# A change to a kernel

A Trainium2 kernel in raw Bass. Each change is traced through the code before it is run; then its result is given, and at the end why.

## The inputs

From the reference program:

~~~python
kernel_name = 'mk_adj_resnorm_d4_adj_r2_1fc909'
~~~

The reference program's inputs, by name, type and shape:

~~~text
x: float32 [4096, 256]
adj: float32 [4096, 4096]
L1_gnn_W: float32 [256, 256]
L2_gnn_W1: float32 [256, 128]
L2_gnn_W2: float32 [128, 128]
L2_gnn_W3: float32 [128, 64]
L2_gnn_W4: float32 [64, 128]
L2_gnn_W5: float32 [128, 128]
L2_gnn_W6: float32 [128, 256]
L3_gnn_W: float32 [256, 256]
L3_gnn_b: float32 [256]
~~~

## The kernel

This version passes the check below. Parts that the changes do not touch are left out, as marked.

~~~python
from contextlib import ExitStack
import concourse.bass as bass
from concourse import mybir
ALU = mybir.AluOpType
ACT = mybir.ActivationFunctionType
AX = mybir.AxisListType
F32 = mybir.dt.float32
F16 = mybir.dt.float16
BF16 = mybir.dt.bfloat16
I32 = mybir.dt.int32
P = 128
LN_EPS = 1e-5
NORM_EPS = 1e-12
EPS = 1e-10
CLIP = 1.0 - 1e-7
TOP = 2.0 ** 14
TINY = 2.0 ** -100
EXPONENT = 0x7F800000
NORMED = 2.0 ** 10
SLOTS = 4
KEPT = 3
GK = 8
MOB, G1, G2, G3, G4, G5, G6, NORM = range(8)
NAMES = ["mob", "g1", "g2", "g3", "g4", "g5", "g6", "norm"]
class Chain:
    def __init__(self, eng, sem, base=0):
        self.eng, self.sem, self.base, self.n = eng, sem, base, 0
    def __call__(self, ins):
        ins.then_inc(self.sem, 1)
        self.n += 1
        self.eng.wait_ge(self.sem, self.base + self.n)
def build(nc, x, adj, w_mob, w1, w2, w3, w4, w5, w6, w_norm_t, b_rows, out):
    N, D = x.shape
    T = N // P
    K = N // P
    NG = K // GK
    GROUPS = T // SLOTS
    H = w1.shape[1]
    H2 = w3.shape[1]
    WZ = D + 2
    WIDTH = {MOB: D, G1: H, G2: H, G3: H2, G4: H2, G5: H, G6: H, NORM: D}
    CHUNKS = T // 4
    ctx = ExitStack()
    with ctx:
        def sb(name, shape, dt=F32):
            return ctx.enter_context(nc.sbuf_tensor(name, shape, dt))
        made = {}
        def sem(name):
            if name not in made:
                made[name] = ctx.enter_context(nc.semaphore(name))
            return made[name]
# ... lines 52 to 80 left out
        def at(name, stage, value):
            early = name[:2] == "z_" and name != "z_split" or name == "dve_scales"
            before = ["inc", MOB, G1, NORM, G2, G3, G4, G5, G6] if early else ["inc", *range(8)]
            return sem(name), sum(total(name, s) for s in before[:before.index(stage)]) + value
        CONV_STEPS = {G1: 1, G2: 1, G3: 2, G4: 1, G5: 2, G6: 4}
        pairs_dram = nc.dram_tensor("adj_pairs", [T, P, K * 2 * P], F16, kind="Internal").ap()
        x_dram = nc.dram_tensor("x_rows_out", [GROUPS, P, SLOTS * D], F32, kind="Internal").ap()
        bank = ctx.enter_context(nc.psum_tensor("bank", [P, 8, 512], F32))
        X = sb("X", [P, T, D])
        Z = sb("Z", [P, T, WZ])
        ZP = sb("ZP", [P, T * 2 * WZ], F16)
        TILE = K * 2 * P
        ARENA = 5 * TILE
        arena = sb("arena", [P, ARENA], F16)
        RAW = arena[:, 0:4 * N].bitcast(F32).rearrange("p (b n) -> p b n", b=2)
        ROWS = arena[:, 4 * N:7 * N].rearrange("p (c n) -> p c n", c=3)
        PAIR = arena[:, 7 * N:9 * N].rearrange("p (g k h i) -> p g k h i", g=NG, k=GK, h=2)
        MASK = arena[:, 9 * N:10 * N].rearrange("p (g k i) -> p g k i", g=NG, k=GK)
        STAY = arena[:, 0:T * KEPT * 2 * P].rearrange("p (t k h i) -> p t k h i", k=KEPT, h=2, i=P)
        RING = arena[:, T * KEPT * 2 * P:(T * KEPT + 2 * (K - KEPT)) * 2 * P].rearrange(
            "p (s k h i) -> p s k h i", s=2, h=2, i=P)
        ZB = Z[:, :, :].rearrange("p t f -> p (t f)").bitcast(F16)
        SPARES = [place[:, T * 2 * H:T * 2 * H + T * 2 * P].rearrange("p (t h i) -> p t h i", h=2, i=P)
                  for place in (ZP, ZB)]
        XH = X[:, :, :].rearrange("p t f -> p (t f)").bitcast(F16)
        SPARES += [XH[:, n * T * 2 * P:(n + 1) * T * 2 * P].rearrange("p (t h i) -> p t h i", h=2, i=P)
                   for n in range(2)]
        def kept(stage):
            return KEPT + {MOB: 0, G1: 1, G2: 3, G3: 4, G4: 4, G5: 4, G6: 1, NORM: 1}[stage]
        def streamed(stage, half):
            return (kept(stage), K // 2 + 1) if half == 0 else (K // 2 + 1, K)
        LATE = Z[:, :, :].rearrange("p t f -> p (t f)")[:, T * WZ - (2 * D + H) * (D // P):]
# ... lines 113 to 116 left out
        w4_sb = sb("w4_sb", [H2, H])
# ... lines 118 to 135 left out
        count_parts = sb("count_parts", [P, T, NG])
        count = sb("count", [P, T])
        root_count = sb("root_count", [P, T])
        row_scale = sb("row_scale", [P, T])
        row_inv = sb("row_inv", [P, T])
        row_sum = sb("row_sum", [P, T])
# ... lines 142 to 144 left out
        unscales = sb("unscales", [P, 2, T])
        unscale_norm = sb("unscale_norm", [P, T])
        norm_factor = sb("norm_factor", [P, T])
        inv_degree = sb("inv_degree", [P, T])
        w_tops = sb("w_tops", [P, 11])
        row_top = sb("row_top", [P, 1])
        ones_col = sb("ones_col", [P, 1])
        w_sums = sb("w_sums", [1, 8])
        gains = sb("gains", [1, 8])
        z_factor = sb("z_factor", [P, T])
        gamma1 = sb("gamma1", [P, T])
        deg_root = sb("deg_root", [P, T])
        norm_bound = sb("norm_bound", [P, T])
# ... lines 158 to 163 left out
        stat = sb("stat", [P, 16])
# ... lines 165 to 178 left out
        junk_abs = [y4[:, 2:4, :].rearrange("p s f -> p (s f)").bitcast(BF16),
                    xs4[:, 2:4, :].rearrange("p s f -> p (s f)").bitcast(BF16)]
# ... lines 181 to 184 left out
        USED = (T * KEPT + 2 * (K - KEPT)) * 2 * P
        junk_mob = arena[:, USED:USED + SLOTS * D].bitcast(BF16).rearrange("p (s f) -> p s f", f=D)
        zT = arena[:, USED + SLOTS * D:USED + SLOTS * D + 2 * D].bitcast(F32)
        TURNED = [[bank[:, 3 * u + c, :].bitcast(F16) for c in range(3)] for u in range(2)]
        def turned_pairs(place):
            return place[:, 0:D].bitcast(F16).rearrange("p (h c i) -> p h c i", h=2, i=P)
# ... lines 191 to 193 left out
        def zp_view(stage):
            w = WZ if stage == MOB else (D if stage == "inc" else WIDTH[stage])
            place = ZB if stage in (G1, G3, G5, NORM) else ZP
            return place[:, 0:T * 2 * w].rearrange("p (t h f) -> p t h f", h=2, f=w)
        def unscale_of(stage):
            return unscale_norm if stage == NORM else unscales[:, stage % 2, :]
        block = ctx.enter_context(nc.Block())
        @block.sync
        def _(sp):
            def load_rows(t, b, g):
                sp.dma_start(RAW[:, b, g * GK * P:(g + 1) * GK * P],
                             adj_rows[t, :, g * GK * P:(g + 1) * GK * P]).then_inc(sem(f"raw_in{b}{g}"), 16)
            for g in range(NG):
                load_rows(0, 0, g)
            for c in range(4):
                part = slice(c * T // 4, (c + 1) * T // 4)
                sp.dma_start(X[:, part, :], x_rows[:, part, :]).then_inc(sem(f"x_in{c}"), 16)
            for g in range(NG):
                load_rows(1, 1, g)
            for dst, src in ((wmob_sb[:, :, :], w_mob.rearrange("(c p) f -> p c f", p=P)),
                             (w1_sb[:, :, :], w1.rearrange("(c p) f -> p c f", p=P)),
                             (w2_sb[:, :], w2), (w3_sb[:, :], w3), (w4_sb[:, :], w4), (w5_sb[:, :], w5),
                             (w6_sb[:, :], w6), (wnorm_sb[:, :, :], w_norm_t.rearrange("(c p) f -> p c f", p=P)),
                             (b_sb[:, :], b_rows)):
                sp.dma_start(dst, src).then_inc(sem("weights_in"), 16)
            for g in range(NG):
                sp.wait_ge(sem("rows_split"), g + 1)
                load_rows(2, 0, g)
            def pair_of_tiles(i):
                for b in range(2):
                    t = 2 * i + b
                    for g in range(NG):
                        n = NG * t + g
                        sp.wait_ge(sem("pairs_done"), n + 1)
                        sp.dma_start(pairs_dram[t, :, g * GK * 2 * P:(g + 1) * GK * 2 * P],
                                     PAIR[:, g, :, :, :].rearrange("p k h i -> p (k h i)")).then_inc(
                                         sem(f"pairs_stored{g}"), 16)
                        if not (isinstance(t, int) and t + 3 >= T):
                            sp.wait_ge(sem("rows_split"), n + NG + 1)
                            load_rows(t + 3, 1 - b, g)
            pair_of_tiles(0)
            with sp.Fori(1, T // 2 - 2) as i:
                pair_of_tiles(i)
            pair_of_tiles(T // 2 - 2)
            pair_of_tiles(T // 2 - 1)
            sp.wait_ge(sem("group_used"), NG * T)
            for g in range(NG):
                sp.wait_ge(sem(f"pairs_stored{g}"), 16 * T)
            def load_half(stage, t, s, half):
                a, z = streamed(stage, half)
                sp.dma_start(RING[:, s % 2, a - KEPT:z - KEPT, :, :].rearrange("p k h i -> p (k h i)"),
                             pairs_dram[t, :, a * 2 * P:z * 2 * P]).then_inc(sem(f"ring_in{s % 2}{half}"), 16)
            def load_kept(c):
                tiles = slice(c * T // 4, (c + 1) * T // 4)
                sp.dma_start(STAY[:, tiles, :, :, :].rearrange("p t k h i -> p t (k h i)"),
                             pairs_dram[tiles, :, 0:KEPT * 2 * P].rearrange("t p f -> p t f")).then_inc(
                                 sem("kept_in"), 16)
            load_kept(0)
            for stage in range(8):
                def load_spare(n):
                    sp.dma_start(SPARES[n].rearrange("p t h i -> p t (h i)"),
                                 pairs_dram[:, :, (KEPT + n) * 2 * P:(KEPT + n + 1) * 2 * P].rearrange(
                                     "t p f -> p t f")).then_inc(sem(f"spare_in{n}"), 16)
                def load_x(c):
                    groups = slice(c * GROUPS // 4, (c + 1) * GROUPS // 4)
                    sp.dma_start(X[:, c * T // 4:(c + 1) * T // 4, :].rearrange("p (g s) f -> p g (s f)", s=SLOTS),
                                 x_dram[groups].rearrange("g p f -> p g f")).then_inc(sem(f"x_back{c}"), 16)
# ... lines 261 to 281 left out
                def load_spare_group(n, g):
                    tiles = bass.ds(SLOTS * g, SLOTS)
                    sp.dma_start(SPARES[n][:, tiles, :, :].rearrange("p t h i -> p t (h i)"),
                                 pairs_dram[tiles, :, (KEPT + n) * 2 * P:(KEPT + n + 1) * 2 * P].rearrange(
                                     "t p f -> p t f")).then_inc(sem(f"spare_in{n}"), 16)
                filled = {G1: (1, 2), G2: (3,)}.get(stage, ())
                load_group(0)
                if stage == G1:
                    sp.wait_ge(*at("z_split", G1, T))
                for n in filled:
                    load_spare_group(n, 0)
# ... lines 293 to 297 left out
        def _(pe):
            def turn(dst, src):
                return pe.transpose(dst, src, ident[:, :])
            def turn_max(stage):
                pe.wait_ge(*at("z_max_ready", stage, 1))
                turn(bank[0:1, 7, 0:P], z_max[:, :]).then_inc(sem("z_max_turned"), 1)
            def send_scale(stage):
                pe.wait_ge(*at("z_pair_ready", stage, 1))
                pe.matmul(bank[:, 7, 256:258], ones[0:1, :], z_pair[:, :], start=True, stop=True).then_inc(
                    sem("z_pair_sent"), 1)
            def scale_read(stage):
                pe.wait_ge(*at("z_scale_ready", stage, 1))
            zp0 = zp_view("inc")
            def turn_group(n, g):
                pe.wait_ge(sem("rows_split"), n + 1)
                if not (isinstance(n, int) and n < 2):
                    pe.wait_ge(sem("pairs_done"), n - 1)
                    pe.wait_ge(sem("mask_done"), n - 1)
                for c in range(3):
                    for kk in range(GK):
                        mm = pe.transpose(TURNED[g % 2][c][:, kk * P:(kk + 1) * P],
                                          ROWS[:, c, (g * GK + kk) * P:(g * GK + kk + 1) * P], ident16[:, :])
                mm.then_inc(sem("turned"), 1)
            def multiply_group(t, g):
                n = NG * t + g
                pe.wait_ge(sem("pairs_done"), n + 1)
                pe.wait_ge(sem("mask_done"), n + 1)
                if g == 0 and not (isinstance(t, int) and t == 0):
                    pe.wait_ge(*at("acc_read", "inc", t))
                for kk in range(GK):
# ... lines 328 to 331 left out
                    def mm(side, lhs, rhs, start=False, stop=False):
                        return pe.matmul(bank[:, 6, side * D:(side + 1) * D], lhs, rhs, start=start, stop=stop,
                                         skip_group_check=True)
# ... lines 335 to 338 left out
                    last = mm(1, MASK[:, g, kk, :], zp0[:, k, 1, :], stop=z)
                last.then_inc(sem("group_used"), 1)
            def turn_x(stage, t, src, b):
                pe.wait_ge(*at("xp_ready", stage, t + 1))
                pe.wait_ge(*at("xT_ready", stage, t))
                pe.sem_inc(sem("pe_marks"), 1)
                for h in range(2):
                    for c in range(D // P):
                        mm = pe.transpose(turned_pairs(b)[:, h, c, :], src[:, h, c * P:(c + 1) * P], ident16[:, :])
                mm.then_inc(sem("xs_turned"), 1)
            def product_x(stage, t, src, w, width, b):
                pe.wait_ge(*at("xT_ready", stage, t + 1))
                pe.wait_ge(*at("prod_read", stage, t))
                pairs = turned_pairs(src)
                for c in range(D // P):
                    for h, hw in ((0, 0), (0, 1), (1, 0)):
                        mm = pe.matmul(b[:, 0:width], pairs[:, h, c, :], w[:, c, hw, :], start=c + h + hw == 0,
                                       stop=c == D // P - 1 and h == 1)
                mm.then_inc(sem("prod_ready"), 1)
            def pair_of_tiles(i):
                for b in range(2):
                    t = 2 * i + b
                    for g in range(NG):
                        n = NG * t + g
                        if not (isinstance(n, int) and n + 2 >= NG * T):
                            turn_group(n + 2, (g + 2) % NG)
                        multiply_group(t, g)
                        if isinstance(t, int) and t == 0:
                            if g == 3:
                                pe.wait_ge(*at("z_scale_ready", "inc", 1))
                                pe.wait_ge(sem("w_max_ready"), 1)
                                turn(bank[0:3, 7, 0:P], w_tops[:, 8:11]).then_inc(sem("w_turned"), 1)
                            continue
                        if isinstance(t, int) and t == 1 and g == 0:
                            pe.wait_ge(sem("w_diag_ready"), 1)
                            pe.matmul(bank[:, 7, 264:270], ones[:, :], w_diag[:, :], start=True,
                                      stop=True).then_inc(sem("w_sent"), 1)
                        if isinstance(t, int) and t == 1 and g == 1:
                            pe.wait_ge(sem("w_scale_ready"), 1)
                        late = isinstance(t, int) and t == 1
                        if late and g == 3:
                            pe.wait_ge(sem("w_pairs_ready"), 1)
                        if g == 1:
                            turn_x("inc", t - 1, xp4[:, 0, :, :], bank[:, 7, 0:D])
                        if g == (3 if late else 2):
                            product_x("inc", t - 1, xT, wp_mob, D, bank[:, 7, D:2 * D])
            pe.wait_ge(sem("ident_ready"), 3)
# ... lines 386 to 396 left out
            def small_turn(stage, t, w):
                pe.wait_ge(*at("acc_read", stage, t + 1))
                pe.wait_ge(*at("rT_ready", stage, t))
                pe.sem_inc(sem("pe_marks"), 1)
                turn(bank[0:w, 6, 0:P], r[:, 0:w]).then_inc(sem("r_turned"), 1)
            def small_product(stage, t, w, weights, wo):
                pe.wait_ge(*at("rT_ready", stage, t + 1))
                pe.wait_ge(*at("small_read", stage, t))
                pe.matmul(bank[:, 7, 0:wo], xT[0:w, 0:P], weights, start=True, stop=True).then_inc(
                    sem("small_ready"), 1)
            def turn_z4(stage, t):
                pe.wait_ge(*at("small_read", stage, t + 1))
                pe.wait_ge(*at("zT_ready", stage, t))
                turn(bank[:, 4, 0:P], z4[:, :]).then_inc(sem("z_turned"), 1)
            def product_z4(stage, t):
                pe.wait_ge(*at("zT_ready", stage, t + 1))
                pe.wait_ge(*at("prod_read", stage, t))
                pe.matmul(bank[:, 5, 0:H], zT[:, 0:P], w5_sb[:, :], start=True, stop=True).then_inc(
                    sem("prod_ready"), 1)
            def after(stage, t):
                if stage in (G1, G2):
                    weights, wo = (w2_sb[:, :], H) if stage == G1 else (w3_sb[:, :], H2)
                    return [(12, lambda: small_turn(stage, t, H)),
                            (19, lambda: small_product(stage, t, H, weights, wo))]
                if stage == G4:
                    return [(13, lambda: small_turn(stage, t, H2)),
                            (18, lambda: small_product(stage, t, H2, w4_sb[:, :], H)),
                            (24, lambda: turn_z4(stage, t)), (29, lambda: product_z4(stage, t))]
                if stage == G6:
                    return [(12, lambda: small_turn(stage, t, H)),
                            (19, lambda: small_product(stage, t, H, w6_sb[:, :], D))]
                if stage == NORM:
                    return [(8, lambda: turn_x(stage, t, xp4[:, 0, :, :], bank[:, 4, :])),
                            (16, lambda: product_x(stage, t, zT, wp_norm, D, bank[:, 5, :]))]
                return []
            def after_group(g):
                steps = []
                for s in range(SLOTS):
                    t = SLOTS * g + s
                    steps.append((8 * s + 2, lambda t=t, s=s: turn_x(MOB, t, xp4[:, s, :, :], bank[:, 6, :])))
                    steps.append((8 * s + 6, lambda t=t: product_x(MOB, t, xT, wp1, H, bank[:, 7, :])))
                return steps
            def sum_tops():
                pe.wait_ge(sem("tops_ready"), 1)
                turn(bank[0:1, 7, 0:P], row_top[:, :])
                pe.matmul(bank[0:1, 7, 384:392], ones_col[:, :], w_tops[:, 0:8], start=True, stop=True).then_inc(
                    sem("tops_sent"), 1)
# ... lines 444 to 539 left out
            for _, step in after(NORM, T - 1):
                step()
        @block.gpsimd
        def _(pool):
            nc.gpsimd.memset(ident[:, :], 0.0).then_inc(sem("ident_zero"), 1)
            nc.gpsimd.memset(ones_col[:, :], 1.0)
            nc.gpsimd.memset(ones[:, :], 1.0).then_inc(sem("ident_ready"), 1)
            pool.wait_ge(sem("ident_zero"), 1)
            nc.gpsimd.affine_select(out=ident[:, :], in_=ident[:, :], compare_op=ALU.not_equal, fill=1.0,
                                    base=0, pattern=[[-1, P]], channel_multiplier=1).then_inc(sem("ident_ready"), 1)
            pool.wait_ge(sem("ident_ready"), 2)
            nc.gpsimd.tensor_copy(ident16[:, :], ident[:, :]).then_inc(sem("ident_ready"), 1)
            pool.wait_ge(sem("w_scale_ready"), 1)
            for n, (w_sb, wp) in enumerate(((wmob_sb, wp_mob), (w1_sb, wp1), (wnorm_sb, wp_norm))):
                nc.gpsimd.tensor_scalar(w_sb[:, :, :], w_sb[:, :, :], w_scales[:, n:n + 1], None,
                                        ALU.mult).then_inc(sem("w_scaled"), 1)
                pool.wait_ge(sem("w_scaled"), n + 1)
                nc.gpsimd.tensor_copy(wp[:, :, 0, :], w_sb[:, :, :]).then_inc(sem("w_high_done"), 1)
                pool.wait_ge(sem("w_high_done"), n + 1)
                nc.gpsimd.tensor_tensor(wp[:, :, 1, :], w_sb[:, :, :], wp[:, :, 0, :], ALU.subtract).then_inc(
                    sem("w_pairs_ready"), 1)
            with pool.Fori(0, T) as t:
                pool.wait_ge(*at("xs_ready", "inc", t + 1))
                nc.gpsimd.tensor_copy(X[:, t, :], xs).then_inc(sem("x_kept"), 1)
            with pool.Fori(0, GROUPS) as g:
                pool.wait_ge(sem("x_stored"), 16 * g + 16)
                pool.sem_inc(sem("x_kept"), 1)
            with pool.Fori(0, T) as t:
                pool.wait_ge(*at("rows_ready", G6, t + 1))
                nc.gpsimd.tensor_copy(X[:, t, :], xs).then_inc(sem("x_kept"), 1)
        @block.scalar
        def _(act):
            def A(*args, **kw):
                return nc.scalar.activation(*args, **kw)
            def A_at(*args, **kw):
                act.sem_inc(sem("act_marks"), 1)
                return A(*args, **kw)
            def split_high(stage, src):
                zp = zp_view(stage)
                w = zp.shape[3]
                act.wait_ge(*at("z_scale_ready", stage, 1))
                for c in range(CHUNKS):
                    A(zp[:, 4 * c:4 * c + 4, 0, :], src[:, 4 * c:4 * c + 4, 0:w], ACT.Copy,
                      scale=z_scale[:, 0:1]).then_inc(sem("z_high_done"), 1)
            def sum_magnitudes(t, i, b, g):
                act.wait_ge(sem(f"raw_in{b}{g}"), 16 * i + 16)
                if not (isinstance(t, int) and NG * t + g < 2):
                    act.wait_ge(sem("magnitudes"), NG * t + g - 1)
                A_at(junk_abs[g % 2], RAW[:, b, g * GK * P:(g + 1) * GK * P], ACT.Abs,
                     accum_out=abs_parts[:, t, g:g + 1]).then_inc(sem("magnitudes"), 1)
            def high_rows(t, b, g):
                act.wait_ge(sem("row_scale_ready"), t + 1)
                if not (isinstance(t, int) and t == 0):
                    act.wait_ge(sem("turned"), NG * t + g + 1 - NG)
                A_at(ROWS[:, 0, g * GK * P:(g + 1) * GK * P], RAW[:, b, g * GK * P:(g + 1) * GK * P], ACT.Copy,
                     scale=row_scale[:, bass.ds(t, 1)], accum_out=sum_parts[:, t, g:g + 1]).then_inc(
                         sem("high_rows_done"), 1)
            def copy_mask(n, g):
                act.wait_ge(sem("turned"), n + 1)
                if not (isinstance(n, int) and n < NG):
                    act.wait_ge(sem("group_used"), n + 1 - NG)
                A(MASK[:, g, :, :].rearrange("p k i -> p (k i)"), TURNED[g % 2][2], ACT.Copy).then_inc(
                    sem("mask_done"), 1)
            def root_count_of(t):
                act.wait_ge(sem("counted"), t + 1)
                A_at(root_count[:, bass.ds(t, 1)], count[:, bass.ds(t, 1)], ACT.Sqrt).then_inc(sem("count_rooted"), 1)
            def root_var(stage, t, n=1):
                act.wait_ge(*at("var_ready", stage, t + 1))
                A(stat[:, 1:2], stat[:, 0:1], ACT.Sqrt).then_inc(sem("dev_ready"), 1)
            def keep_xT(stage, t, dst, b):
                act.wait_ge(*at("xs_turned", stage, t + 1))
                act.wait_ge(*at("prod_ready", stage, t))
                A(dst[:, :].bitcast(F16), b[:, 0:D].bitcast(F16), ACT.Copy).then_inc(sem("xT_ready"), 1)
            def squares(t):
                act.wait_ge(*at("xs_ready", "inc", t + 1))
                A_at(junk_sq[:, 0, :], xs, ACT.Square, accum_out=x_sq[:, bass.ds(t, 1)]).then_inc(sem("x_squared"), 1)
            def keep_product(t):
                act.wait_ge(*at("prod_ready", "inc", t + 1))
                A_at(junk_sq[:, 1, :], bank[:, 7, D:2 * D], ACT.Square,
                     scale=w_back[:, 0:1], accum_out=m_sq[:, bass.ds(t, 1)]).then_inc(sem("m_squared"), 1)
                A_at(Z[:, t, 0:D], bank[:, 7, D:2 * D], ACT.Copy, scale=w_back[:, 0:1]).then_inc(
                    sem("prod_read"), 1)
            def bound_x(n):
                tiles = slice(n * T // 8, (n + 1) * T // 8)
                act.wait_ge(sem(f"x_in{n // 2}"), 16)
                if n > 0:
                    act.wait_ge(sem("x_bounded"), n)
                else:
                    act.wait_ge(sem("magnitudes"), NG)
                A(junk_abs[0], X[:, tiles, :].rearrange("p t f -> p (t f)"), ACT.Abs,
                  accum_out=x_max[:, n:n + 1]).then_inc(sem("x_bounded"), 1)
            for g in range(NG):
                sum_magnitudes(0, 0, 0, g)
            for g in range(NG):
                high_rows(0, 0, g)
            bound_x(0)
            copy_mask(0, 0)
            bound_x(1)
            copy_mask(1, 1)
            bound_x(2)
            bound_x(3)
            act.wait_ge(sem("x_bounded"), 4)
            for g in range(NG):
                sum_magnitudes(1, 0, 1, g)
            split_high("inc", X)
            def pair_of_tiles(i):
                for b in range(2):
                    t = 2 * i + b
                    fixed = isinstance(t, int)
                    for g in range(NG):
                        n = NG * t + g
                        if not (fixed and t + 1 >= T):
                            high_rows(t + 1, 1 - b, g)
                        if not (fixed and n + 2 >= NG * T):
                            copy_mask(n + 2, (g + 2) % NG)
                        if not (fixed and t + 2 >= T):
                            sum_magnitudes(t + 2, i + 1, b, g)
                        if g == 1:
                            root_count_of(t)
                        if fixed and t == 0:
                            continue
                        if g == 0:
                            root_var("inc", t - 1)
                        if g == 1:
                            squares(t - 1)
                        if g == 2:
                            keep_xT("inc", t - 1, xT, bank[:, 7, :])
                        if g == 3:
                            keep_product(t - 1)
# ... lines 669 to 676 left out
            act.wait_ge(sem("factor_in1"), 1)
            A(roots[:, :, :], roots_in[:, :, :], ACT.Sqrt).then_inc(sem("factor_out1"), 1)
            act.wait_ge(sem("factor_in2"), 1)
            A(bt[:, 1, :], bt[:, 0, :], ACT.Ln).then_inc(sem("factor_out2"), 1)
# ... lines 681 to 723 left out
            def keep_half(stage, t, b):
                w = WIDTH[stage]
                act.wait_ge(*at("agg_done", stage, t + 1))
                act.wait_ge(*at("acc_read", stage, t))
                A_at(half[:, 0:w], bank[:, b, w:2 * w], ACT.Copy, scale=unscale_of(stage)[:, bass.ds(t, 1)]).then_inc(
                    sem("half_ready"), 1)
            def keep_rT(stage, t, func):
                w = WIDTH[stage]
                act.wait_ge(*at("r_turned", stage, t + 1))
                A(xT[0:w, 0:P], bank[0:w, 6, 0:P], func).then_inc(sem("rT_ready"), 1)
# ... lines 734 to 759 left out
        def _(dve):
            V = nc.vector
            def find_max(stage, bounds, two_axes=False):
                V.tensor_reduce(z_max[:, :], bounds, AX.XY if two_axes else AX.X, ALU.max,
                                apply_absolute_value=True).then_inc(sem("z_max_ready"), 1)
            def scales(stage, link):
                gain, top = gains[:, stage:stage + 1] if stage in range(G1, NORM) else 1.0, gains[:, G1:G1 + 1]
                if stage == G1:
                    gain = 1.0
                else:
                    dve.wait_ge(*at("z_max_turned", stage, 1))
                    top = z_top[:, 0:1]
                    link(V.tensor_reduce(top, bank[0:1, 7, 0:P], AX.X, ALU.max))
                link(V.tensor_scalar(z_top[:, 1:2], top, gain, TINY, ALU.mult, ALU.max))
                link(V.tensor_scalar(z_top[:, 2:3].bitcast(I32), z_top[:, 1:2].bitcast(I32), EXPONENT, None,
                                     ALU.bitwise_and))
                link(V.reciprocal(z_top[:, 3:4], z_top[:, 2:3]))
                V.tensor_scalar(z_pair[:, 0:1], z_top[:, 3:4], TOP, None, ALU.mult)
                V.tensor_scalar(z_pair[:, 1:2], z_top[:, 2:3], 1.0 / TOP, None, ALU.mult).then_inc(
                    sem("z_pair_ready"), 1)
                dve.wait_ge(*at("z_pair_sent", stage, 1))
                if stage == "inc":
                    V.tensor_copy(z_scale[:, :], bank[:, 7, 256:258]).then_inc(sem("z_scale_ready"), 1)
                    return
                link(V.tensor_copy(z_scale[:, :], bank[:, 7, 256:258]))
                if stage == MOB:
                    V.tensor_scalar(z_factor[:, :], bt[:, 8, :], z_scale[:, 0:1], None, ALU.mult)
                if stage == NORM:
                    V.tensor_scalar(norm_factor[:, :], deg_root[:, :], z_scale[:, 0:1], None, ALU.mult)
                    V.scalar_tensor_tensor(unscale_norm[:, :], row_inv[:, :], z_scale[:, 1:2], roots[:, 2, :],
                                           ALU.mult, ALU.mult).then_inc(sem("z_scale_ready"), 1)
                else:
                    V.tensor_scalar(unscale_of(stage)[:, :], row_inv[:, :], z_scale[:, 1:2], None,
                                    ALU.mult).then_inc(sem("z_scale_ready"), 1)
                dve.wait_ge(*at("z_scale_ready", stage, 1))
            def write_z(link, stage, t, src, factor):
                zp = zp_view(stage)
                link(V.tensor_scalar(zp[:, t, 0, :], src, factor, None, ALU.mult))
                V.scalar_tensor_tensor(zp[:, t, 1, :], src, factor, zp[:, t, 0, :], ALU.mult,
                                       ALU.subtract).then_inc(sem("z_split"), 1)
            def bound_z(t, src, done):
                V.tensor_reduce(z_bound[:, bass.ds(t, 1)], src, AX.X, ALU.max,
                                apply_absolute_value=True).then_inc(sem(done), 1)
            def split_low(stage, src):
                zp = zp_view(stage)
                w = zp.shape[3]
                for c in range(CHUNKS):
                    for_c = slice(4 * c, 4 * c + 4)
                    dve.wait_ge(*at("z_high_done", stage, c + 1))
                    V.scalar_tensor_tensor(zp[:, for_c, 1, :], src[:, for_c, 0:w], z_scale[:, 0:1],
                                           zp[:, for_c, 0, :], ALU.mult, ALU.subtract).then_inc(
                                               sem("z_low_done"), 1)
            def mean_var(link, src, n=0):
                link(V.bn_stats(bn6[:, n, :], src))
                dve.sem_inc(sem("dve_marks"), 1)
                link(V.bn_aggr(mv[:, n, :], bn6[:, n, :]))
            def norm_ready(stage, link, src):
                mean_var(link, src)
                V.tensor_scalar(stat[:, 0:1], mv[:, 0, 1:2], LN_EPS, None, ALU.add).then_inc(sem("var_ready"), 1)
            def norm_rows(stage, link, t, dst, src, ready):
                dve.wait_ge(*at("dev_ready", stage, t + 1))
                link(V.reciprocal(stat[:, 2:3], stat[:, 1:2]))
                V.tensor_scalar(dst, src, mv[:, 0, 0:1], stat[:, 2:3], ALU.subtract, ALU.mult).then_inc(
                    sem(ready), 1)
            def split_x(link, n, src, factor):
                link(V.tensor_scalar(xp4[:, n, 0, :], src, factor, None, ALU.mult))
                V.scalar_tensor_tensor(xp4[:, n, 1, :], src, factor, xp4[:, n, 0, :], ALU.mult,
                                       ALU.subtract).then_inc(sem("xp_ready"), 1)
            READ, SCALE, EDGE = 5, 4, 6
            def scale_of_rows(t):
                link = Chain(dve, sem("dve_scale_of"), SCALE * t)
                dve.wait_ge(sem("magnitudes"), NG * t + NG)
                link(V.tensor_reduce(stat[:, 3:4], abs_parts[:, t, :], AX.X, ALU.add))
                link(V.tensor_scalar(stat[:, 4:5], stat[:, 3:4], 1.0, None, ALU.add))
                link(V.tensor_scalar(stat[:, 5:6].bitcast(I32), stat[:, 4:5].bitcast(I32), EXPONENT, None,
                                     ALU.bitwise_and))
                link(V.reciprocal(stat[:, 6:7], stat[:, 5:6]))
                V.tensor_scalar(row_inv[:, bass.ds(t, 1)], stat[:, 5:6], 1.0 / TOP, None, ALU.mult)
                V.tensor_scalar(row_scale[:, bass.ds(t, 1)], stat[:, 6:7], TOP, None, ALU.mult).then_inc(
                    sem("row_scale_ready"), 1)
            def split_rows(t, b, g):
                n = NG * t + g
                quarter = slice(g * GK * P, (g + 1) * GK * P)
                dve.wait_ge(sem("high_rows_done"), n + 1)
                if not (isinstance(t, int) and t == 0):
                    dve.wait_ge(sem("turned"), n + 1 - NG)
                V.tensor_scalar(ROWS[:, 2, quarter], RAW[:, b, quarter], 0.0, None, ALU.is_gt, ALU.add,
                                accum_out=count_parts[:, t, g:g + 1])
                V.scalar_tensor_tensor(ROWS[:, 1, quarter], RAW[:, b, quarter], row_scale[:, bass.ds(t, 1)],
                                       ROWS[:, 0, quarter], ALU.mult, ALU.subtract).then_inc(sem("rows_split"), 1)
            def copy_pairs(n, t, g):
                dve.wait_ge(sem("turned"), n + 1)
                if not (isinstance(n, int) and n < NG):
                    dve.wait_ge(sem("group_used"), n + 1 - NG)
                    dve.wait_ge(sem(f"pairs_stored{g}"), 16 * t)
                for c in range(2):
                    last = V.tensor_copy(PAIR[:, g, :, c, :], TURNED[g % 2][c].rearrange("p (k i) -> p k i", i=P))
                last.then_inc(sem("pairs_done"), 1)
            def total_rows(t):
                V.tensor_reduce(row_sum[:, bass.ds(t, 1)], sum_parts[:, t, :], AX.X, ALU.add)
                V.tensor_reduce(count[:, bass.ds(t, 1)], count_parts[:, t, :], AX.X, ALU.add).then_inc(
                    sem("counted"), 1)
            def edge_factors(t):
                link = Chain(dve, sem("dve_edge"), EDGE * t)
                one = bass.ds(t, 1)
                dve.wait_ge(sem("count_rooted"), t + 1)
                link(V.tensor_scalar(stat[:, 8:9], root_count[:, one], NORM_EPS, None, ALU.max))
                link(V.reciprocal(stat[:, 9:10], stat[:, 8:9]))
                link(V.tensor_tensor(row_sum[:, one], row_sum[:, one], row_inv[:, one], ALU.mult))
                link(V.scalar_tensor_tensor(stat[:, 10:11], count[:, one], stat[:, 9:10], row_sum[:, one],
                                            ALU.mult, ALU.add))
                link(V.reciprocal(stat[:, 11:12], stat[:, 10:11]))
                V.tensor_scalar(stat[:, 12:13], row_inv[:, one], z_scale[:, 1:2], stat[:, 11:12], ALU.mult, ALU.mult)
                link(V.tensor_scalar(stat[:, 13:14], stat[:, 9:10], z_scale[:, 1:2], stat[:, 11:12], ALU.mult,
                                     ALU.mult))
            def read_sums(t):
                link = Chain(dve, sem("dve_read"), READ * t)
                dve.wait_ge(sem("group_used"), NG * t + NG)
                link(V.scalar_tensor_tensor(yb, bank[:, 6, 0:D], stat[:, 12:13], X[:, t, :], ALU.mult, ALU.add))
                V.scalar_tensor_tensor(y, bank[:, 6, D:2 * D], stat[:, 13:14], yb, ALU.mult, ALU.add).then_inc(
                    sem("acc_read"), 1)
                if not (isinstance(t, int) and t + 2 >= T):
                    scale_of_rows(t + 2)
                dve.wait_ge(*at("acc_read", "inc", t + 1))
                norm_ready("inc", link, y)
            def finish_rows(t):
                if not (isinstance(t, int) and t == 0):
                    dve.wait_ge(*at("xs_turned", "inc", t))
                    dve.wait_ge(sem("x_squared"), t)
                    dve.wait_ge(*at("x_kept", "inc", t))
                link = Chain(dve, sem("dve_read"), READ * t + READ - 2)
                norm_rows("inc", link, t, xs, y, "xs_ready")
                dve.wait_ge(*at("xs_ready", "inc", t + 1))
                split_x(link, 0, xs, NORMED)
            def top_weights():
# ... lines 895 to 901 left out
                for n, w_sb in enumerate((wmob_sb, w1_sb, wnorm_sb)):
                    last = V.tensor_reduce(w_tops[:, 8 + n:9 + n], w_sb[:, :, :], AX.XY, ALU.max,
                                           apply_absolute_value=True)
                last.then_inc(sem("w_max_ready"), 1)
            def scale_weights():
                link = Chain(dve, sem("dve_w"))
                dve.wait_ge(sem("w_turned"), 1)
                link(V.tensor_reduce(w_top[:, 0:1], bank[0:3, 7, 0:P], AX.X, ALU.max))
                link(V.tensor_scalar(w_top[:, 1:2], w_top[:, 0:1], TINY, None, ALU.max))
                link(V.tensor_scalar(w_top[:, 2:3].bitcast(I32), w_top[:, 1:2].bitcast(I32), EXPONENT, None,
                                     ALU.bitwise_and))
                link(V.reciprocal(w_top[:, 3:4], w_top[:, 2:3]))
                V.tensor_scalar(w_diag[:, 0:3], ident[0:3, 0:3], w_top[:, 3:4], TOP, ALU.mult, ALU.mult)
                V.tensor_scalar(w_diag[:, 3:6], ident[0:3, 0:3], w_top[:, 2:3], 1.0 / TOP, ALU.mult,
                                ALU.mult).then_inc(sem("w_diag_ready"), 1)
            def keep_weight_scales():
                dve.wait_ge(sem("w_sent"), 1)
                V.tensor_copy(w_scales[:, :], bank[:, 7, 264:270])
                V.tensor_scalar(w_back[:, :], bank[:, 7, 267:269], 1.0 / NORMED, None, ALU.mult).then_inc(
                    sem("w_scale_ready"), 1)
            scale_of_rows(0)
            for g in range(NG):
                split_rows(0, 0, g)
            for c in range(2, 4):
                dve.wait_ge(sem(f"x_in{c}"), 16)
                part = slice(c * T // 4, (c + 1) * T // 4)
                V.tensor_reduce(x_max[:, 2 + c:3 + c], X[:, part, :], AX.XY, ALU.max,
                                apply_absolute_value=True).then_inc(sem("x_topped"), 1)
            dve.wait_ge(sem("x_topped"), 2)
            dve.wait_ge(sem("x_bounded"), 4)
            find_max("inc", x_max[:, :])
            scales("inc", Chain(dve, sem("dve_start")))
            copy_pairs(0, 0, 0)
            copy_pairs(1, 0, 1)
            split_low("inc", X)
            scale_of_rows(1)
            def pair_of_tiles(i):
                for b in range(2):
                    t = 2 * i + b
                    fixed = isinstance(t, int)
                    for g in range(NG):
                        n = NG * t + g
                        if g == 0 and not (fixed and t == 0):
                            read_sums(t - 1)
                        if not (fixed and n + 2 >= NG * T):
                            copy_pairs(n + 2, t + (g + 2) // NG, (g + 2) % NG)
                        if fixed and (t, g) == (1, 1):
                            keep_weight_scales()
                        if g == 1 and not (fixed and t == 0):
                            finish_rows(t - 1)
                        if not (fixed and t + 1 >= T):
                            split_rows(t + 1, 1 - b, g)
                        if g == 0:
                            total_rows(t)
                        if g == 2:
                            edge_factors(t)
                        if fixed and (t, g) == (0, 1):
                            top_weights()
                        if fixed and (t, g) == (1, 0):
                            scale_weights()
# ... lines 962 to 968 left out
            def magnitude(dst, src):
                return V.scalar_tensor_tensor(dst, src, -1.0, src, ALU.mult, ALU.max)
            def artanh_in(link, w, u, c, t0, t1):
                link(V.tensor_scalar(t0, c, -1.0, 1.0, ALU.mult, ALU.add))
                link(V.reciprocal(t1, t0))
                link(V.scalar_tensor_tensor(u, c, 2.0, t1, ALU.mult, ALU.mult))
                return V.tensor_scalar(w, u, 1.0, None, ALU.add)
            def artanh_out(link, dst, log_w, w, u, c, t0, t1):
                link(V.tensor_scalar(t0, w, -1.0, 1e-30, ALU.add, ALU.max))
                link(V.reciprocal(t1, t0))
                link(V.tensor_tensor(t0, u, t1, ALU.mult))
                link(V.scalar_tensor_tensor(t1, log_w, 0.5, t0, ALU.mult, ALU.mult))
                link(V.tensor_tensor(dst, t1, c, ALU.max))
# ... lines 982 to 1058 left out
            MOB_STEPS = 62
            def row(n):
                return gt[:, n, :]
# ... lines 1062 to 1185 left out
            OUT_STEPS = 5
# ... lines 1187 to 1208 left out
_INS = ["x", "adj", "L1_gnn_W", "L2_gnn_W1", "L2_gnn_W2", "L2_gnn_W3", "L2_gnn_W4", "L2_gnn_W5", "L2_gnn_W6",
        "L3_gnn_W", "L3_gnn_b"]
def kernel(**inputs):
# ... lines 1212 to 1219 left out
    args = [nc.dram_tensor(f"in_{n}", a.shape, mybir.dt.from_np(a.dtype), kind="ExternalInput").ap()
            for n, a in laid.items()]
    out = nc.dram_tensor("out", laid["x"].shape, F32, kind="ExternalOutput").ap()
# ... lines 1223 to 1226 left out
~~~

## The check

Each version is built for the chip and then run in the instruction-level simulator with its race detector on. The run must end, and the outputs must be finite and agree with the reference within bounds. A version can fail by a data race, a semaphore race, a deadlock, NaN or inf, wrong values, a read of memory that it has not written, or a refusal by the build. The simulator fills memory that was never written with NaN and refuses most reads of bytes that still belong to an earlier tile. The race detector takes semaphore waits and drains, with what follows from them, as order. Queue order serves between TensorE's matmuls and transposes, except in the row-tile case below; on another engine it does not order a compute instruction's write after an earlier compute instruction's read, whatever the distance. It also counts as data races, when nothing orders them, two engines on one PSUM bank and 32-partition quadrant, reads included; two matmuls from different row tiles of one tiling mode into one bank and quadrant; and two Pool instructions in which different Q7 cores both read or both write the same 16 partitions, the cores being counted from each operand's start partition. A wait on an engine's compute instruction covers its earlier compute instructions. Most reads of SBUF or PSUM bytes last written under another tensor's name are refused, padding included.

## Change 1, to the kernel above

~~~diff
--- before.py
+++ after.py
@@ -15,6 +15,7 @@
 CLIP = 1.0 - 1e-7
 TOP = 2.0 ** 14
 TINY = 2.0 ** -100
+LEAST = 2.0 ** -14
 EXPONENT = 0x7F800000
 NORMED = 2.0 ** 10
 SLOTS = 4
@@ -148,6 +149,7 @@
         inv_degree = sb("inv_degree", [P, T])
         w_tops = sb("w_tops", [P, 11])
         row_top = sb("row_top", [P, 1])
+        least = sb("least", [P, 1], F16)
         ones_col = sb("ones_col", [P, 1])
         w_sums = sb("w_sums", [1, 8])
         gains = sb("gains", [1, 8])
@@ -218,6 +220,7 @@
                 sp.dma_start(dst, src).then_inc(sem("weights_in"), 16)
             for g in range(NG):
                 sp.wait_ge(sem("rows_split"), g + 1)
+                sp.wait_ge(sem("row_sums_done"), g + 1)
                 load_rows(2, 0, g)
             def pair_of_tiles(i):
                 for b in range(2):
@@ -230,6 +233,7 @@
                                          sem(f"pairs_stored{g}"), 16)
                         if not (isinstance(t, int) and t + 3 >= T):
                             sp.wait_ge(sem("rows_split"), n + NG + 1)
+                            sp.wait_ge(sem("row_sums_done"), n + NG + 1)
                             load_rows(t + 3, 1 - b, g)
             pair_of_tiles(0)
             with sp.Fori(1, T // 2 - 2) as i:
@@ -312,8 +316,7 @@
                 pe.wait_ge(sem("rows_split"), n + 1)
                 if not (isinstance(n, int) and n < 2):
                     pe.wait_ge(sem("pairs_done"), n - 1)
-                    pe.wait_ge(sem("mask_done"), n - 1)
-                for c in range(3):
+                for c in range(2):
                     for kk in range(GK):
                         mm = pe.transpose(TURNED[g % 2][c][:, kk * P:(kk + 1) * P],
                                           ROWS[:, c, (g * GK + kk) * P:(g * GK + kk + 1) * P], ident16[:, :])
@@ -419,9 +422,9 @@
                     return [(12, lambda: small_turn(stage, t, H)),
                             (19, lambda: small_product(stage, t, H, weights, wo))]
                 if stage == G4:
-                    return [(13, lambda: small_turn(stage, t, H2)),
-                            (18, lambda: small_product(stage, t, H2, w4_sb[:, :], H)),
-                            (24, lambda: turn_z4(stage, t)), (29, lambda: product_z4(stage, t))]
+                    return [(10, lambda: small_turn(stage, t, H2)),
+                            (17, lambda: small_product(stage, t, H2, w4_sb[:, :], H)),
+                            (24, lambda: turn_z4(stage, t)), (31, lambda: product_z4(stage, t))]
                 if stage == G6:
                     return [(12, lambda: small_turn(stage, t, H)),
                             (19, lambda: small_product(stage, t, H, w6_sb[:, :], D))]
@@ -543,6 +546,7 @@
         def _(pool):
             nc.gpsimd.memset(ident[:, :], 0.0).then_inc(sem("ident_zero"), 1)
             nc.gpsimd.memset(ones_col[:, :], 1.0)
+            nc.gpsimd.memset(least[:, :], LEAST)
             nc.gpsimd.memset(ones[:, :], 1.0).then_inc(sem("ident_ready"), 1)
             pool.wait_ge(sem("ident_zero"), 1)
             nc.gpsimd.affine_select(out=ident[:, :], in_=ident[:, :], compare_op=ALU.not_equal, fill=1.0,
@@ -583,26 +587,28 @@
                       scale=z_scale[:, 0:1]).then_inc(sem("z_high_done"), 1)
             def sum_magnitudes(t, i, b, g):
                 act.wait_ge(sem(f"raw_in{b}{g}"), 16 * i + 16)
-                if not (isinstance(t, int) and NG * t + g < 2):
-                    act.wait_ge(sem("magnitudes"), NG * t + g - 1)
-                A_at(junk_abs[g % 2], RAW[:, b, g * GK * P:(g + 1) * GK * P], ACT.Abs,
+                if not (isinstance(t, int) and NG * t + g == 0):
+                    act.wait_ge(sem("magnitudes"), NG * t + g)
+                A_at(junk_abs[0], RAW[:, b, g * GK * P:(g + 1) * GK * P], ACT.Abs,
                      accum_out=abs_parts[:, t, g:g + 1]).then_inc(sem("magnitudes"), 1)
-            def high_rows(t, b, g):
+            def sum_rows(t, b, g):
                 act.wait_ge(sem("row_scale_ready"), t + 1)
-                if not (isinstance(t, int) and t == 0):
-                    act.wait_ge(sem("turned"), NG * t + g + 1 - NG)
-                A_at(ROWS[:, 0, g * GK * P:(g + 1) * GK * P], RAW[:, b, g * GK * P:(g + 1) * GK * P], ACT.Copy,
+                if not (isinstance(t, int) and NG * t + g == 0):
+                    act.wait_ge(sem("row_sums_done"), NG * t + g)
+                A_at(junk_abs[1], RAW[:, b, g * GK * P:(g + 1) * GK * P], ACT.Copy,
                      scale=row_scale[:, bass.ds(t, 1)], accum_out=sum_parts[:, t, g:g + 1]).then_inc(
-                         sem("high_rows_done"), 1)
-            def copy_mask(n, g):
+                         sem("row_sums_done"), 1)
+            def copy_pairs(n, t, g):
                 act.wait_ge(sem("turned"), n + 1)
                 if not (isinstance(n, int) and n < NG):
                     act.wait_ge(sem("group_used"), n + 1 - NG)
-                A(MASK[:, g, :, :].rearrange("p k i -> p (k i)"), TURNED[g % 2][2], ACT.Copy).then_inc(
-                    sem("mask_done"), 1)
+                    act.wait_ge(sem(f"pairs_stored{g}"), 16 * t)
+                for c, done in enumerate(("high_turned", "pairs_done")):
+                    A(PAIR[:, g, :, c, :], TURNED[g % 2][c].rearrange("p (k i) -> p k i", i=P),
+                      ACT.Copy).then_inc(sem(done), 1)
             def root_count_of(t):
                 act.wait_ge(sem("counted"), t + 1)
-                A_at(root_count[:, bass.ds(t, 1)], count[:, bass.ds(t, 1)], ACT.Sqrt).then_inc(sem("count_rooted"), 1)
+                A_at(root_count[:, bass.ds(t, 1)], count[:, bass.ds(t, 1)], ACT.Sqrt, scale=1.0 / LEAST).then_inc(sem("count_rooted"), 1)
             def root_var(stage, t, n=1):
                 act.wait_ge(*at("var_ready", stage, t + 1))
                 A(stat[:, 1:2], stat[:, 0:1], ACT.Sqrt).then_inc(sem("dev_ready"), 1)
@@ -631,11 +637,11 @@
             for g in range(NG):
                 sum_magnitudes(0, 0, 0, g)
             for g in range(NG):
-                high_rows(0, 0, g)
+                sum_rows(0, 0, g)
             bound_x(0)
-            copy_mask(0, 0)
+            copy_pairs(0, 0, 0)
             bound_x(1)
-            copy_mask(1, 1)
+            copy_pairs(1, 0, 1)
             bound_x(2)
             bound_x(3)
             act.wait_ge(sem("x_bounded"), 4)
@@ -649,9 +655,9 @@
                     for g in range(NG):
                         n = NG * t + g
                         if not (fixed and t + 1 >= T):
-                            high_rows(t + 1, 1 - b, g)
+                            sum_rows(t + 1, 1 - b, g)
                         if not (fixed and n + 2 >= NG * T):
-                            copy_mask(n + 2, (g + 2) % NG)
+                            copy_pairs(n + 2, t + (g + 2) // NG, (g + 2) % NG)
                         if not (fixed and t + 2 >= T):
                             sum_magnitudes(t + 2, i + 1, b, g)
                         if g == 1:
@@ -840,22 +846,26 @@
             def split_rows(t, b, g):
                 n = NG * t + g
                 quarter = slice(g * GK * P, (g + 1) * GK * P)
-                dve.wait_ge(sem("high_rows_done"), n + 1)
+                dve.wait_ge(sem("row_scale_ready"), t + 1)
                 if not (isinstance(t, int) and t == 0):
                     dve.wait_ge(sem("turned"), n + 1 - NG)
-                V.tensor_scalar(ROWS[:, 2, quarter], RAW[:, b, quarter], 0.0, None, ALU.is_gt, ALU.add,
-                                accum_out=count_parts[:, t, g:g + 1])
+                V.scalar_tensor_tensor(ROWS[:, 2, quarter], RAW[:, b, quarter], 0.0,
+                                       least[:, :].to_broadcast([P, GK * P]), ALU.is_gt, ALU.mult,
+                                       accum_out=count_parts[:, t, g:g + 1]).then_inc(sem("positives_done"), 1)
+                dve.wait_ge(sem("positives_done"), n + 1)
+                V.scalar_tensor_tensor(ROWS[:, 0, quarter], RAW[:, b, quarter], row_scale[:, bass.ds(t, 1)],
+                                       ROWS[:, 2, quarter], ALU.mult, ALU.add).then_inc(sem("high_rows_done"), 1)
+                dve.wait_ge(sem("high_rows_done"), n + 1)
                 V.scalar_tensor_tensor(ROWS[:, 1, quarter], RAW[:, b, quarter], row_scale[:, bass.ds(t, 1)],
                                        ROWS[:, 0, quarter], ALU.mult, ALU.subtract).then_inc(sem("rows_split"), 1)
-            def copy_pairs(n, t, g):
-                dve.wait_ge(sem("turned"), n + 1)
+            def write_mask(n, g):
+                dve.wait_ge(sem("high_turned"), n + 1)
                 if not (isinstance(n, int) and n < NG):
                     dve.wait_ge(sem("group_used"), n + 1 - NG)
-                    dve.wait_ge(sem(f"pairs_stored{g}"), 16 * t)
-                for c in range(2):
-                    last = V.tensor_copy(PAIR[:, g, :, c, :], TURNED[g % 2][c].rearrange("p (k i) -> p k i", i=P))
-                last.then_inc(sem("pairs_done"), 1)
+                V.tensor_scalar(MASK[:, g, :, :], PAIR[:, g, :, 0, :], 0.0, None, ALU.is_gt).then_inc(
+                    sem("mask_done"), 1)
             def total_rows(t):
+                dve.wait_ge(sem("row_sums_done"), NG * t + NG)
                 V.tensor_reduce(row_sum[:, bass.ds(t, 1)], sum_parts[:, t, :], AX.X, ALU.add)
                 V.tensor_reduce(count[:, bass.ds(t, 1)], count_parts[:, t, :], AX.X, ALU.add).then_inc(
                     sem("counted"), 1)
@@ -865,8 +875,9 @@
                 dve.wait_ge(sem("count_rooted"), t + 1)
                 link(V.tensor_scalar(stat[:, 8:9], root_count[:, one], NORM_EPS, None, ALU.max))
                 link(V.reciprocal(stat[:, 9:10], stat[:, 8:9]))
+                V.tensor_scalar(stat[:, 14:15], stat[:, 9:10], 1.0 / LEAST, None, ALU.mult)
                 link(V.tensor_tensor(row_sum[:, one], row_sum[:, one], row_inv[:, one], ALU.mult))
-                link(V.scalar_tensor_tensor(stat[:, 10:11], count[:, one], stat[:, 9:10], row_sum[:, one],
+                link(V.scalar_tensor_tensor(stat[:, 10:11], count[:, one], stat[:, 14:15], row_sum[:, one],
                                             ALU.mult, ALU.add))
                 link(V.reciprocal(stat[:, 11:12], stat[:, 10:11]))
                 V.tensor_scalar(stat[:, 12:13], row_inv[:, one], z_scale[:, 1:2], stat[:, 11:12], ALU.mult, ALU.mult)
@@ -919,6 +930,7 @@
                 V.tensor_copy(w_scales[:, :], bank[:, 7, 264:270])
                 V.tensor_scalar(w_back[:, :], bank[:, 7, 267:269], 1.0 / NORMED, None, ALU.mult).then_inc(
                     sem("w_scale_ready"), 1)
+            dve.wait_ge(sem("ident_ready"), 3)
             scale_of_rows(0)
             for g in range(NG):
                 split_rows(0, 0, g)
@@ -931,8 +943,8 @@
             dve.wait_ge(sem("x_bounded"), 4)
             find_max("inc", x_max[:, :])
             scales("inc", Chain(dve, sem("dve_start")))
-            copy_pairs(0, 0, 0)
-            copy_pairs(1, 0, 1)
+            write_mask(0, 0)
+            write_mask(1, 1)
             split_low("inc", X)
             scale_of_rows(1)
             def pair_of_tiles(i):
@@ -943,14 +955,14 @@
                         n = NG * t + g
                         if g == 0 and not (fixed and t == 0):
                             read_sums(t - 1)
-                        if not (fixed and n + 2 >= NG * T):
-                            copy_pairs(n + 2, t + (g + 2) // NG, (g + 2) % NG)
                         if fixed and (t, g) == (1, 1):
                             keep_weight_scales()
                         if g == 1 and not (fixed and t == 0):
                             finish_rows(t - 1)
                         if not (fixed and t + 1 >= T):
                             split_rows(t + 1, 1 - b, g)
+                        if not (fixed and n + 2 >= NG * T):
+                            write_mask(n + 2, (g + 2) % NG)
                         if g == 0:
                             total_rows(t)
                         if g == 2:
~~~

### Trace

**Step 1. The diff, hunk by hunk.**
- `LEAST` = 2^-14; new `least` [P,1] F16, memset on Pool before `ones`.
- SP: `row_sums_done` waits added beside `rows_split` before reloading RAW.
- `turn_group`: two components instead of three, and the `mask_done` wait dropped. TURNED banks 3u+2 go unused.
- G4 `after`: positions 13/18/24/29 become 10/17/24/31.
- ACT: `sum_magnitudes` uses only `junk_abs[0]`; `sum_rows` replaces `high_rows` and writes `junk_abs[1]`; `copy_pairs` moves here with the new `high_turned`; Sqrt gets scale 2^14.
- DVE: `split_rows` makes mask, high and low rows; `write_mask` makes MASK from PAIR; `total_rows` waits on `row_sums_done`; `stat[:,14:15]` is added; `ident_ready` is awaited first; `write_mask` goes after `split_rows`.

**Step 2. Who writes `least` before it is read?** Pool memsets `least`, then `ones` with an `ident_ready` increment. DVE runs `dve.wait_ge(sem("ident_ready"), 3)` before `scale_of_rows(0)`. Three Pool instructions each add one, so 3 needs all of them, and a wait on an engine's compute instruction covers its earlier compute instructions. Closed.

**Step 3. Are the numbers right?** High is fp16(v + 2^-14) for positive v and fp16(v) otherwise; low is v − high, so the pair still sums to v. A positive v gives at least 2^-14, a normal fp16, so `is_gt 0.0` on transposed high yields 1. Zero gives 0 and a negative gives nothing above 0, so mask 0. The residual near −2^-14 has spacing 2^-24, no coarser than an fp16 subnormal.

The count becomes c·2^-14. Sqrt with `scale=1.0 / LEAST` returns √c. `stat[:,14:15]` is 2^14/√c, and count times it is c/√c as before. `stat[:,13:14]` still uses `stat[:,9:10]`, and MASK is still 0 or 1. `sum_rows` sums the same scaled RAW as before. Whether a left-out line uses `count` is not shown.

**Step 4. `split_rows` order on DVE.** With t=0, g=0, n=0: wait `row_scale_ready` 1, write `ROWS[:,2]`, wait `positives_done` 1, write `ROWS[:,0]`, wait `high_rows_done` 1, write `ROWS[:,1]`. Each same-engine read follows a completion wait.

Has RAW landed? `row_scale_ready` follows `magnitudes` NG·t+NG, whose ACT reads followed `raw_in`. For t=1, g=0, n=4: `turned` 1 orders the overwrite of ROWS after the transposes of group 0. The old DVE reads of ROWS[:,0] and ROWS[:,2] precede `rows_split` 1 or an awaited increment. The operands are SBUF, with F32 and F16 inputs as the low-row instruction already mixes; all start at partition 0, so the quadrant hazard does not arise.

**Step 5. RAW reuse.** `load_rows(2,0,g)` waits g+1 on both semaphores. At t=1, b=1, g=0, n=4: loading tile 4 into buffer 0, which holds tile 2, waits 9 on both; tile 2 group 0 is index 8. ACT and DVE readers are both covered. At the end, do STAY loads overtake the last `sum_rows`? ACT issues `copy_pairs` of (T-1,1) after `sum_rows(T-1,3)`, and its `pairs_done` leads to `group_used`, which SP awaits. Closed.

**Step 6. The junk buffers.** `sum_magnitudes` waits for every earlier one, `sum_rows` likewise on `row_sums_done`. `bound_x(0)` waits `magnitudes` NG, and `x_bounded` 4 is awaited before `sum_magnitudes(1,...)`. The buffers overlay `y4` and `xs4` slots 2:4; DVE has waited for both, through `scale_of_rows` and `total_rows`, before the later stages.

**Step 7. TURNED, PAIR and MASK.** `turn_group(n)` waits `pairs_done` n-1, meaning group n-2 in the same TURNED half was copied; that increment is on the second ACT copy and covers the first. So PE and ACT do not meet on a bank, and DVE no longer reads those banks. Does ACT overwrite PAIR while `write_mask` still reads it? For n=4: ACT waits `group_used` 1; PE's group 0 waited `mask_done` 1, so the mask read is over. `pairs_stored0` ≥ 16 covers the DMA. MASK's overwrite also waits `group_used` 1. `write_mask(n)` waits `high_turned` n+1, after the high copy has completed.

**Step 8. Deadlock, first trips.** ACT: magnitudes 0–3, `sum_rows` 0–3, `bound_x(0)`, `copy_pairs(0)` needing `turned` 1. That needs `rows_split` 1, which DVE reaches without `x_bounded`. DVE then waits `x_bounded` 4; ACT reaches it after `copy_pairs(1)`, which needs only `turned` 2. PE's prologue is partly left out and unchanged.

**Step 9. Deadlock, middle and last.** At n=4 (t=1, g=0): PE issues `turn_group(6)`, needing `rows_split` 7 (DVE step 2) and `pairs_done` 5 (ACT step 2). ACT's `sum_rows(2,0)` needs `row_scale_ready` 3 from `read_sums(0)`, which needs `group_used` 4, PE's step 3. DVE's `split_rows(2,0)` needs `turned` 5; `write_mask(6)` needs `high_turned` 7, from ACT after PE's turn. `total_rows(1)` needs `row_sums_done` 8, done in ACT steps 0–3. Only then comes `scale_weights`; PE waits for `w_diag_ready` after `turn_group(6)` and `multiply_group(1,0)`, whose mask 5 came at DVE step 2. No cycle. Other middle trips have the same distances. At t=T-1 the guards on t+1 and n+2 end ACT, DVE and PE alike.

**Step 10. `edge_factors` and totals.** The unlinked `stat[:,14:15]` write precedes a linked `row_sum` instruction, whose wait covers it. Links remain six, equal to `EDGE`. `total_rows` waits for ACT's `sum_parts`; `count_parts` is covered by `positives_done`.

**Step 11. G4 positions.** Order is kept: 10 < 17 < 24 < 31. `aggregate` is left out; NG=4 (from `g == 3`) and GK=8 give K=32, so 31 is a valid k if positions are k. Each step keeps its waits.

**Step 12. Legality.** ACT reads fp16 PSUM and writes SBUF, which the PSUM page of the Trainium skill permits. Pool touches only SBUF. The skill does not say whether `scalar_tensor_tensor` accumulates by addition; some risk stays there.

**Step 13. Forecast.** No fault was found. The riskiest new access is DVE reading PAIR for the mask while ACT refills it, closed by `pe.wait_ge(sem("mask_done"), n + 1)` before `group_used`. A pass is expected, with residual doubt on the accumulator form, `count` elsewhere and position 31.

Verdict before the run: it passes the check (chance of passing: 80 in 100).

### Result

The version passed the check.

## Why change 1 passed

A near version failed with a data race:

~~~text
PsumBankConflict: PSUM bank conflict (core 0): Activation READ(bank) and the earlier DVE READ(bank) both use PSUM bank 0, partitions 0-31, and nothing orders them: the earlier instruction is DVE instruction #45 and engine Activation is only synchronized with DVE instructions through #44.
Prior Instruction I-11781 : DVE TensorScalarPtr wait:S[turned]>=3 out=[dt.float16@arena_set+38912:[[40960, 128], [1, 1024]]] in=[dt.float16@bank_set:[[8192, 128], [1, 1024]], 0] op0=AluOpType.is_gt reverse0=False op1=AluOpType.bypass reverse1=False apply_transpose=False is_tensor_scalar_addr=False is_scalar_tensor_tensor=False is_tensor_tensor_scan=False negate_second_output=False  update:S[mask_done]++1
[cut]
~~~

From that version to this one (the hunks that bear on the fault; 2 others are left out):

~~~diff
--- before.py
+++ after.py
@@ -317,5 +317,4 @@
                 if not (isinstance(n, int) and n < 2):
                     pe.wait_ge(sem("pairs_done"), n - 1)
-                    pe.wait_ge(sem("mask_done"), n - 1)
                 for c in range(2):
                     for kk in range(GK):
@@ -605,7 +604,7 @@
                     act.wait_ge(sem("group_used"), n + 1 - NG)
                     act.wait_ge(sem(f"pairs_stored{g}"), 16 * t)
-                for c in range(2):
-                    last = A(PAIR[:, g, :, c, :], TURNED[g % 2][c].rearrange("p (k i) -> p k i", i=P), ACT.Copy)
-                last.then_inc(sem("pairs_done"), 1)
+                for c, done in enumerate(("high_turned", "pairs_done")):
+                    A(PAIR[:, g, :, c, :], TURNED[g % 2][c].rearrange("p (k i) -> p k i", i=P),
+                      ACT.Copy).then_inc(sem(done), 1)
             def root_count_of(t):
                 act.wait_ge(sem("counted"), t + 1)
@@ -861,9 +860,9 @@
                                        ROWS[:, 0, quarter], ALU.mult, ALU.subtract).then_inc(sem("rows_split"), 1)
             def write_mask(n, g):
-                dve.wait_ge(sem("turned"), n + 1)
+                dve.wait_ge(sem("high_turned"), n + 1)
                 if not (isinstance(n, int) and n < NG):
                     dve.wait_ge(sem("group_used"), n + 1 - NG)
-                V.tensor_scalar(MASK[:, g, :, :].rearrange("p k i -> p (k i)"), TURNED[g % 2][0], 0.0, None,
-                                ALU.is_gt).then_inc(sem("mask_done"), 1)
+                V.tensor_scalar(MASK[:, g, :, :], PAIR[:, g, :, 0, :], 0.0, None, ALU.is_gt).then_inc(
+                    sem("mask_done"), 1)
             def total_rows(t):
                 dve.wait_ge(sem("row_sums_done"), NG * t + NG)
~~~

The change moves the pair copies to ACT and builds the mask on DVE. The place that could most easily break is the PSUM bank holding the turned high rows.

In the near version `write_mask` waited on `turned` and read `TURNED[g % 2][0]` itself. ACT's `copy_pairs` waits on the same `turned` count and reads the same bank, and nothing orders the two reads.

The message names DVE waiting `S[turned]>=3`, so n=2, and writing offset 38912 = 36864 + 2·1024, which is MASK group 2. The bank is 0, that is `TURNED[0][0]`. The other party is an Activation read, likely `copy_pairs` of group 2; its instruction is cut off.

The rule comes from the message and from the PSUM page: two engines on one bank and quadrant conflict, reads included. That page measured ScalarE and VectorE reads colliding on trn2.

Now DVE reads `PAIR[:, g, :, 0, :]` in SBUF after `dve.wait_ge(sem("high_turned"), n + 1)`, so ACT alone reads the turned banks. That also makes `pairs_done` enough in `turn_group`: both ACT copies are then complete and DVE has no read left there. PAIR stays intact while DVE reads it, because ACT's refill waits `group_used`, and the multiply before that waits `mask_done`.

In the kernel before the change DVE and ACT read different TURNED banks: components 0 and 1 against component 2.

The trace in hindsight. The forecast was right. Step 7 decided it: ACT and PE are ordered on each TURNED half by `pairs_done`, DVE no longer reads those banks, and the PAIR refill is held by `group_used` behind `mask_done`. The run settles, for the simulator, the doubts on the accumulator of `scalar_tensor_tensor` in step 12, on other uses of `count` in step 3 and on position 31. Steps 8 and 11 rested partly on left-out lines, the PE prologue and `aggregate`.

To carry over. When a PSUM evacuation moves to another engine, list every engine that still reads that bank: two engines' reads of one bank and quadrant, released by the same semaphore with nothing else ordering them, collide, so make one wait for the other's increment, or let one engine read it and have the other take the SBUF copy after that copy's own increment.
